# A change to a kernel

A Trainium2 kernel in raw Bass. Each change is traced through the code before it is run; then its result is given, and at the end why.

## The inputs

From the reference program:

~~~python
kernel_name = 'mk_gnn_preln_d4_gnn_r32_c1ab6c'
~~~

The reference program's inputs, by name, type and shape:

~~~text
x: float32 [3125, 128]
src: int32 [103125]
dst: int32 [103125]
edge_type_8: int32 [103125]
L0_gnn_W_root: float32 [128, 128]
L0_gnn_W_rel: float32 [128, 128]
L0_gnn_b_rel: float32 [128]
L0_gnn_gamma: float32 [128]
L0_gnn_beta: float32 [128]
L1_gnn_W_self0: float32 [128, 128]
L1_gnn_W_neigh0: float32 [128, 128]
L1_gnn_b0: float32 [128]
L1_gnn_W_self1: float32 [128, 128]
L1_gnn_W_neigh1: float32 [128, 128]
L1_gnn_b1: float32 [128]
L2_gnn_W_src: float32 [128, 128]
L2_gnn_b_src: float32 [128]
L2_gnn_W_dst: float32 [128, 128]
L2_gnn_b_dst: float32 [128]
L2_gnn_att: float32 [8, 16]
L2_gnn_bias_out: float32 [128]
L2_gnn_ln_gamma: float32 [128]
L2_gnn_ln_beta: float32 [128]
L3_gnn_w1: float32 [8, 128, 128]
L3_gnn_sl1: float32 [128, 128]
L3_gnn_b1: float32 [128]
L3_gnn_w2: float32 [8, 128, 128]
L3_gnn_sl2: float32 [128, 128]
L3_gnn_b2: float32 [128]
~~~

## The kernel

This version passes the check below. Parts that the changes do not touch are left out, as marked.

~~~python
from contextlib import ExitStack
import concourse.bass as bass
from concourse import mybir
F32 = mybir.dt.float32
I32 = mybir.dt.int32
F16 = mybir.dt.float16
B16 = mybir.dt.bfloat16
ALU = mybir.AluOpType
ACT = mybir.ActivationFunctionType
AX = mybir.AxisListType
ENG = mybir.EngineType
P = 128
N = 3125
E = 103125
NT = -(-N // P)
NP = NT * P
LAST = N - (NT - 1) * P
ET = -(-E // P)
U = 13
IT = ET // U
PARTS = ((0, 3), (3, 6), (6, 9), (9, 11), (11, U))
W = 4096 + P
PAIRS = 33
PW = PAIRS * P
PIECES = 2 * ET
PT = U
RING = 3
SEG = 4 * P
R = 8
HEADS = 8
HD = P // HEADS
RW = P + HEADS
NCH = 8
CH = NP // NCH
EPS = 1e-5
BIG = 1e30
STRIDE = 512 - P
BANKS = 8
LASTFIRST = NP - P
HI = NT
WD = 4
CELLS = HI * WD
KT = 7
STEPS_OF = 19
SLOTS = STEPS_OF + 1
EPOCHS = 84
STEPS = EPOCHS * STEPS_OF
QUARTER = STEPS // 4
GROUP = 4
WINDOWS = EPOCHS // GROUP
SPANNED = GROUP * STEPS_OF + 1
CHUNK = 112
CHUNKS = 7
DST = CHUNK * WD
BLOCKS = CHUNK * CHUNKS
assert EPOCHS % GROUP == 0 and STEPS % 4 == 0 and STEPS >= ET + BLOCKS - 1 and KT * P >= BLOCKS
assert BLOCKS * WD >= N and SLOTS % 4 == 0 and SLOTS // 4 * CELLS <= 512
assert PIECES <= PT * P and N + ET + P - 1 <= PW and ET % U == 0 and ET * P >= E and CH * 4 <= 2048
class Lane:
    def __init__(self, eng, sem):
        self.eng, self.sem, self.n = eng, sem, 0
    def after(self, *marks):
        if self.n:
            self.eng.wait_ge(self.sem, self.n)
        for sem, n in marks:
            self.eng.wait_ge(sem, n)
        return self.eng
    def need(self, *marks):
        for sem, n in marks:
            self.eng.wait_ge(sem, n)
        return self.eng
    def did(self, ins):
        ins.then_inc(self.sem, 1)
        self.n += 1
        return (self.sem, self.n)
    def now(self):
        return (self.sem, self.n)
class Dma:
    def __init__(self, sem):
        self.sem, self.n = sem, 0
    def did(self, ins):
        ins.then_inc(self.sem, 16)
        self.n += 16
        return (self.sem, self.n)
    def now(self):
        return (self.sem, self.n)
def build(nc, a, out):
    with ExitStack() as ctx:
        def sem(name):
            return ctx.enter_context(nc.semaphore(name))
        def sb(name, shape, dt=F32):
            return ctx.enter_context(nc.sbuf_tensor(name, shape, dt))
        V = Lane(nc.vector, sem("s_dve"))
        A = Lane(nc.scalar, sem("s_act"))
        T = Lane(nc.tensor, sem("s_pe"))
        G = Lane(nc.gpsimd, sem("s_pool"))
# ... lines 97 to 100 left out
        START = 16
# ... lines 102 to 106 left out
        X = sb("X", [P, NT, P])
        H = sb("H", [P, NT, P])
        trio = sb("trio", [P, 3 * NP])
        HT = trio[:, 0:NP]
# ... lines 111 to 146 left out
        sums = ctx.enter_context(nc.psum_tensor("sums", [P, BANKS * 512], F32))
        pb = [sums[:, i * 512:(i + 1) * 512] for i in range(BANKS)]
        bank = sums[:, :].rearrange("p (j c) -> p j c", c=512)
        def dram(name, shape, dt=F32):
            return nc.dram_tensor(name, shape, dt, kind="Internal").ap()
        adj = dram("adj", [P, (KT * P + SPANNED) * CELLS])
        xs_t, xd_t = dram("xs_t", [NP, RW]), dram("xd_t", [W, RW])
        rel_t = dram("rel_t", [R * NP, P])
# ... lines 155 to 169 left out
        def tmp(stack, name, shape, dt=F32):
            return stack.enter_context(nc.sbuf_tensor(name, shape, dt))
        los = tmp(dense, "edge_lo", [P, EPOCHS, STEPS_OF], F16)
        cells = tmp(dense, "edge_cell", [P, EPOCHS, STEPS_OF], F16)
        iota_lo = tmp(dense, "iota_lo", [P, P, STEPS_OF], F16)
        iota_cell = tmp(dense, "iota_cell", [P, CELLS], F16)
        steprow = tmp(dense, "steprow", [1, EPOCHS, 32], I32)
        dstf = invdeg[:, 4 * P:(4 + KT) * P].rearrange("p (k e) -> p k e", e=P)
# ... lines 178 to 193 left out
        iota_s = tmp(early, "iota_s", [P, STEPS])
        iota_ci = tmp(early, "iota_ci", [P, CELLS], I32)
        pid_i = tmp(early, "pid_i", [P, KT], I32)
        pid = tmp(early, "pid", [P, KT])
# ... lines 198 to 240 left out
        io = G.did(G.after().iota(iota_i[:, :], pattern=[[1, P]], base=0, channel_multiplier=0))
        cio = G.did(G.after().iota(iota_ci[:, :], pattern=[[1, CELLS]], base=1, channel_multiplier=0))
        G.did(G.after().memset(ident[:, :], 0.0))
        idn = G.did(G.after().affine_select(out=ident[:, :], in_=ident[:, :], compare_op=ALU.not_equal, fill=1.0,
# ... lines 245 to 258 left out
        G.did(G.after().tensor_scalar(twice, twice, 1.0, 1.0, ALU.min, ALU.add))
        relled = G.did(G.after().tensor_tensor(relf, dstf[:, :, :],
                                               dstf[:, :, 0:1].to_broadcast([P, KT, P]), ALU.subtract))
        s_seg = Dma(sem("s_segments"))
        nc.sync.wait_ge(*relled)
        s_seg.did(nc.sync.dma_start(rel_tile.rearrange("(k p) e -> p k e", p=P), relf))
        s_seg.did(nc.sync.dma_start(seg_tile[:, 3 * P:SEG].rearrange("(k p) s -> p k s", p=P), twice))
# ... lines 266 to 278 left out
        V.did(V.after().scalar_tensor_tensor(out=starts[:, :], in0=starts[:, :], scalar=float(ET - 1), in1=pid[:, :],
                                             op0=ALU.min, op1=ALU.add))
# ... lines 281 to 289 left out
        def quarters(t):
            return t.rearrange("p (j c) -> p j c", c=QUARTER)
# ... lines 292 to 295 left out
        V.did(V.after().scalar_tensor_tensor(out=digits[:, 0], in0=hi_i[:, 0], scalar=-float(P), in1=srow[:, :, :],
                                             op0=ALU.mult, op1=ALU.add))
# ... lines 298 to 329 left out
        V.did(V.after().tensor_tensor(jr, bs0, b0[:, :].unsqueeze(2).to_broadcast([1, EPOCHS, STEPS_OF]), ALU.subtract))
        V.did(V.after().tensor_scalar(step, jr, float(SLOTS // 4), None, ALU.is_ge))
        for q in (2, 3):
            V.did(V.after().scalar_tensor_tensor(out=step, in0=jr, scalar=float(q * SLOTS // 4), in1=step,
                                                 op0=ALU.is_ge, op1=ALU.add))
        V.did(V.after().tensor_scalar(jr, jr, float(CELLS), None, ALU.mult))
        V.did(V.after().scalar_tensor_tensor(out=step, in0=step, scalar=float(512 - SLOTS // 4 * CELLS), in1=jr,
                                             op0=ALU.mult, op1=ALU.add))
        b0w = b0[:, :].rearrange("p (w g) -> p w g", g=GROUP)
        V.did(V.after().tensor_scalar(b0[:, :], b0[:, :], float(CELLS), None, ALU.mult))
        V.did(V.after().tensor_copy(windowrow[:, :], b0w[:, :, 0]))
        V.did(V.after().tensor_tensor(epochrow[0:1, :, 0:GROUP], b0w,
# ... lines 342 to 347 left out
        V.did(V.after(dsts).scalar_tensor_tensor(out=quarters(rels), in0=quarters(bs[:, :]), scalar=-float(WD),
                                                 in1=bank[:, 4:8, 0:QUARTER], op0=ALU.mult, op1=ALU.add))
        V.did(V.after().tensor_scalar(inside, rels, 0.0, None, ALU.is_ge))
        V.did(V.after().scalar_tensor_tensor(out=inside, in0=rels, scalar=float(WD), in1=inside,
                                             op0=ALU.is_lt, op1=ALU.mult))
        V.did(V.after(looked).scalar_tensor_tensor(out=quarters(rels), in0=bank[:, 0:4, 0:QUARTER], scalar=float(WD),
                                                   in1=quarters(rels), op0=ALU.mult, op1=ALU.add))
        celled = V.did(V.after().scalar_tensor_tensor(out=cells[:, :, :].rearrange("p e k -> p (e k)"), in0=rels,
                                                      scalar=1.0, in1=inside, op0=ALU.add, op1=ALU.mult))
        T.need(idn, s_par.now(), celled)
        for j, n in enumerate(raw):
            tw = T.did(nc.tensor.transpose(pb[4][:, j * P:(j + 1) * P], wraw[n], ident[:, :]))
        A.need(tw)
        for j, n in enumerate(raw):
            A.did(nc.scalar.activation(Wt[n][:, :], pb[4][:, j * P:(j + 1) * P], ACT.Copy))
        wt_ready = A.now()
        last_evac = {b: wt_ready for b in (4, 5, 6, 7)}
        rot = [0]
        def groups(per_bank=4):
            for g in range(0, NT, per_bank):
                b = 4 + rot[0] % 4
                rot[0] += 1
                yield b, list(range(g, min(g + per_bank, NT)))
        def turn(src_tiles, evac, *marks):
            T.need(*marks)
            for b, tiles in groups():
                T.need(last_evac[b])
                for j, t in enumerate(tiles):
                    m = T.did(nc.tensor.transpose(pb[b][:, j * P:(j + 1) * P], src_tiles(t), ident[:, :]))
                last_evac[b] = evac(pb[b][:, 0:len(tiles) * P], tiles, m)
        def product(terms, evac, *marks, per_bank=4, width=P):
            T.need(*marks)
            for b, tiles in groups(per_bank):
                T.need(last_evac[b])
                w = width
                for j, t in enumerate(tiles):
                    for n, (lhs, rhs) in enumerate(terms):
                        m = nc.tensor.matmul(pb[b][:, j * w:(j + 1) * w], lhs[:, t * P:(t + 1) * P], rhs,
                                             start=(n == 0), stop=(n == len(terms) - 1))
                    m = T.did(m)
                last_evac[b] = evac(pb[b][:, 0:len(tiles) * w], tiles, m)
        def tiles_of(arr, tiles):
            return arr[:, tiles[0]:tiles[-1] + 1, :].rearrange("p t d -> p (t d)")
        def cols_of(arr, tiles):
            return arr[:, tiles[0] * P:(tiles[-1] + 1) * P]
        def to(dst, view, func=ACT.Copy):
            def evac(ps, tiles, m):
                A.need(m)
                return A.did(nc.scalar.activation(view(dst, tiles), ps, func))
            return evac
        def add_to_x(ps, tiles, m):
            V.after(m)
            xv = tiles_of(X, tiles)
            return V.did(nc.vector.tensor_tensor(xv, xv, ps, ALU.add))
        def plus_row(dst, row, then=None):
            def evac(ps, tiles, m):
                V.after(m)
                w = row.shape[1]
                rb = row[:, :].unsqueeze(1).to_broadcast([P, len(tiles), w])
                m = V.did(nc.vector.tensor_tensor(dst[:, tiles[0]:tiles[-1] + 1, :],
                                                  ps.rearrange("p (t d) -> p t d", d=w), rb, ALU.add))
                return then(tiles, m) if then else m
            return evac
        def plus_own(ps, tiles, m):
            V.after(m)
            m = V.did(nc.vector.tensor_tensor(tiles_of(H, tiles), ps, tiles_of(B1, tiles), ALU.add))
            A.did(A.after(m).activation(tiles_of(H, tiles), tiles_of(H, tiles), ACT.Relu))
            return m
        def tile_moments(src, tiles):
            V.after()
            for t in tiles:
                m = V.did(nc.vector.bn_stats(halves_of[:, t, :], src[:, t, :]))
            return m
        def join_moments(lo, hi):
            (me, se), (mo, so) = ((halves_of[:, lo:hi, j], halves_of[:, lo:hi, j + 1]) for j in (1, 4))
            twice_mean, diff, var = (st[n][:, lo:hi] for n in ("sum", "diff", "var"))
            V.did(V.after().tensor_tensor(diff, me, mo, ALU.subtract))
            V.did(nc.vector.tensor_tensor(var, se, so, ALU.add))
            V.did(nc.vector.tensor_tensor(twice_mean, me, mo, ALU.add))
            V.did(V.after().scalar_tensor_tensor(out=diff, in0=diff, scalar=P / 4.0, in1=diff, op0=ALU.mult, op1=ALU.mult))
            V.did(V.after().tensor_tensor(var, var, diff, ALU.add))
            m = V.did(V.after().tensor_scalar(var, var, 1.0 / P, EPS, ALU.mult, ALU.add))
            m = A.did(A.after(m).activation(st["sd"][:, lo:hi], var, ACT.Sqrt))
            V.did(V.after(m).reciprocal(st["rstd"][:, lo:hi], st["sd"][:, lo:hi]))
            return V.did(V.after().scalar_tensor_tensor(out=st["shift"][:, lo:hi], in0=twice_mean, scalar=-0.5,
                                                        in1=st["rstd"][:, lo:hi], op0=ALU.mult, op1=ALU.mult))
        def relu_tiles(tiles):
            for t in tiles:
                m = A.did(nc.scalar.activation(H[:, t, :], X[:, t, :], ACT.Relu, bias=st["shift"][:, t:t + 1],
                                               scale=st["rstd"][:, t:t + 1]))
            return m
        def turn_tiles(tiles, m, on_vector=True):
            b = 4 + rot[0] % 4
            rot[0] += 1
            T.need(m, last_evac[b])
            for j, t in enumerate(tiles):
                m = T.did(nc.tensor.transpose(pb[b][:, j * P:(j + 1) * P], H[:, t, :], ident[:, :]))
            if on_vector:
                V.need(m)
                last_evac[b] = V.did(nc.vector.tensor_copy(cols_of(HT, tiles), pb[b][:, 0:len(tiles) * P]))
            else:
                A.need(m)
                last_evac[b] = A.did(nc.scalar.activation(cols_of(HT, tiles), pb[b][:, 0:len(tiles) * P], ACT.Copy))
            return last_evac[b]
        def relu_and_turn(lo, hi, joined):
            A.need(joined)
            for g in range(lo, hi, 4):
                tiles = list(range(g, min(g + 4, hi)))
                m = turn_tiles(tiles, relu_tiles(tiles))
            return m
        s_tab = Dma(sem("s_tab"))
        def slot(t):
            return (rows if t % (2 * U) < U else win)[:, t % U, :]
        def slot_sem(t):
            return (s_row if t % (2 * U) < U else s_odd)[t % U]
        def round_hots(i):
            return (hot, pbc)[i % 2]
        def zeros_into_banks(start, stop):
            for j in range(BANKS):
                w = 1 if stop else 512
                m = nc.tensor.matmul(pb[j][:, 0:w], zeros[:, 0:P], zeros[:, 0:w], start=start, stop=stop)
            return T.did(m)
        def clear_banks():
            T.need(A.now(), V.now())
            return zeros_into_banks(start=True, stop=False)
        def sum_in_banks(table, index, ready):
            hots0, summed0 = cnt[hots_n], cnt[summed_n]
            got0 = {s: cnt[s] for s in (*s_row, *s_odd)}
            def gather_rows_of_tiles():
                nc.gpsimd.wait_ge(*tabled)
                nc.gpsimd.wait_ge(*ready)
                for t in range(ET):
                    nc.gpsimd.wait_ge(summed_n, summed0 + max(0, t - 2 * U + 1))
                    nc.gpsimd.indirect_dma_start(
                        slot(t), None, table[:, :],
                        bass.IndirectOffsetOnAxis(ap=index[:, t:t + 1], axis=0)).then_inc(slot_sem(t), 16)
            def compare_rounds():
                nc.vector.wait_ge(summed_n, summed0)
                for i in range(IT):
                    if i > 1:
                        nc.vector.wait_ge(summed_n, summed0 + (i - 1) * U)
                    for k in range(U):
                        t = i * U + k
                        made = nc.vector.tensor_scalar(round_hots(i)[:, k, :], iota[:, :], rel[:, t:t + 1], None,
                                                       ALU.is_equal)
                    made.then_inc(hots_n, 1)
            def places(i):
                return nc.values_load_multi_w_load_instructions(
                    offrow[0:1, i, 0:U], engines=(ENG.PE,), min_val=0, max_val=BANKS * 512 - P,
                    skip_runtime_bounds_check_because="clamped on the chip")[1]
            def add_tiles():
                nc.tensor.wait_ge(*placed)
                place = places(0)
                for i in range(IT):
                    nc.tensor.wait_ge(hots_n, hots0 + i + 1)
                    for k in range(U):
                        t = i * U + k
                        nc.tensor.wait_ge(slot_sem(t), got0[slot_sem(t)] + 16 * (t // (2 * U) + 1))
                        nc.tensor.matmul(sums[:, bass.ds(place[k], P)], slot(t), round_hots(i)[:, k, :],
                                         start=False, stop=False).then_inc(summed_n, 1)
                    if i < IT - 1:
                        place = places(i + 1)
            gather_rows_of_tiles()
            compare_rounds()
            add_tiles()
            closed = zeros_into_banks(start=False, stop=True)
            cnt[hots_n] += IT
            cnt[summed_n] += ET
            for s in (*s_row, *s_odd):
                cnt[s] += 16 * (IT // 2)
            return closed
        def own_into_banks(w):
            clear_banks()
            for j in range(BANKS):
                lo = j * STRIDE
                n = STRIDE if j < BANKS - 1 else 512
                nc.tensor.matmul(pb[j][:, 0:n], Wt[w][:, :], HT[:, lo:lo + n], start=False, stop=False)
        def fold_bank(j, dst, relu=False, **bias):
            lo, end = j * STRIDE, STRIDE if j < BANKS - 1 else 512
            plain = ACT.Identity if bias else ACT.Copy
            head = dst[:, lo:lo + P]
            A.did(nc.scalar.activation(head, pb[j][:, 0:P], ACT.Relu if relu and j == 0 else plain, **bias))
            m = A.did(nc.scalar.activation(dst[:, lo + P:lo + end], pb[j][:, P:end], ACT.Relu if relu else plain, **bias))
            if j:
                m = V.did(V.after(m).tensor_tensor(head, head, pb[j - 1][:, STRIDE:512], ALU.add))
                if relu:
                    m = V.did(V.after().tensor_scalar(head, head, 0.0, None, ALU.max))
            return m
        def tiles_of_bank(j):
            return list(range(3 * j, 3 * j + 3 if j < BANKS - 1 else NT))
        def turn_bank(j, src, folded, add):
            T.need(folded[j], folded[min(j + 1, BANKS - 1)])
            tiles = tiles_of_bank(j)
            for i, t in enumerate(tiles):
                m = T.did(nc.tensor.transpose(pb[j][:, i * P:(i + 1) * P], src[:, t * P:(t + 1) * P], ident[:, :]))
            last_evac[j] = add(pb[j][:, 0:len(tiles) * P], tiles, m)
            return tiles
        early.close()
        build = ExitStack()
        filled = [tmp(build, f"adj_window{j}", [P, SPANNED * CELLS]) for j in (0, 1)]
        hot_lo = [tmp(build, f"hot_lo{j}", [P, P, STEPS_OF], F16) for j in (0, 1)]
        hot_cell = [tmp(build, f"hot_cell{j}", [P, STEPS_OF, CELLS], F16) for j in (0, 1)]
        G.need(V.now(), T.now(), A.now())
        wiped = [G.did(nc.gpsimd.memset(filled[j][:, :], 0.0)) for j in (0, 1)]
        ehot_n, estep_n, ebuilt_n, eout_n = sem("s_epoch_hots"), sem("s_epoch_steps"), sem("s_epoch_built"), sem("s_epoch_out")
        s_adj = sem("s_adj_stored")
        def compare_epochs():
            V.after()
            for e in range(EPOCHS):
                if e > 1:
                    nc.vector.wait_ge(estep_n, e - 1)
                nc.vector.tensor_tensor(hot_lo[e % 2][:, :, :], iota_lo[:, :, :],
                                        los[:, e, :].unsqueeze(1).to_broadcast([P, P, STEPS_OF]), ALU.is_equal)
                nc.vector.tensor_tensor(hot_cell[e % 2][:, :, :],
                                        iota_cell[:, :].unsqueeze(1).to_broadcast([P, STEPS_OF, CELLS]),
                                        cells[:, e, :].unsqueeze(2).to_broadcast([P, STEPS_OF, CELLS]),
                                        ALU.is_equal).then_inc(ehot_n, 1)
        def count_edges():
            T.need(stepped, A.now())
            for e in range(EPOCHS):
                half = sums[:, (e % 2) * 2048:(e % 2 + 1) * 2048]
                place = nc.values_load_multi_w_load_instructions(
                    steprow[0:1, e, 0:SLOTS], engines=(ENG.PE,), min_val=0, max_val=(SPANNED - 1) * CELLS,
                    skip_runtime_bounds_check_because="made on the chip from counts")[1]
                place = [nc.s_assert_within(v, 0, 2048 - CELLS, skip_runtime_bounds_check_because="made on the chip")
                         for v in place[:STEPS_OF]] + [place[STEPS_OF]]
                if e > 1:
                    nc.tensor.wait_ge(eout_n, e - 1)
                for j in range(4):
                    nc.tensor.matmul(half[:, j * 512:j * 512 + SLOTS // 4 * CELLS], zeros[:, 0:P],
                                     zeros[:, 0:SLOTS // 4 * CELLS], start=True, stop=False)
                nc.tensor.wait_ge(ehot_n, e + 1)
                for k in range(STEPS_OF):
                    m = nc.tensor.matmul(half[:, bass.ds(place[k], CELLS)], hot_lo[e % 2][:, :, k], hot_cell[e % 2][:, k, :],
                                         start=False, stop=False)
                m.then_inc(estep_n, 1)
                if e:
                    nc.tensor.wait_ge(eout_n, e)
                    nc.tensor.matmul(half[:, 0:CELLS], ident[:, :],
                                     filled[(e - 1) // GROUP % 2][:, bass.ds(place[STEPS_OF], CELLS)],
                                     start=False, stop=False)
                for j in range(4):
                    m = nc.tensor.matmul(half[:, j * 512:j * 512 + 1], zeros[:, 0:P], zeros[:, 0:1], start=False, stop=True)
                m.then_inc(ebuilt_n, 1)
        def move_out():
            A.need(stepped)
            for w in range(WINDOWS):
                at = nc.values_load_multi_w_load_instructions(
                    epochrow[0:1, w, 0:GROUP], engines=(ENG.Activation,), min_val=0,
                    max_val=(SPANNED - SLOTS) * CELLS, skip_runtime_bounds_check_because="made on the chip from counts")[1]
                if w < 2:
                    nc.scalar.wait_ge(*wiped[w])
                else:
                    nc.scalar.wait_ge(s_adj, 16 * (w - 1))
                for g in range(GROUP):
                    e = w * GROUP + g
                    nc.scalar.wait_ge(ebuilt_n, e + 1)
                    if e:
                        nc.scalar.wait_ge(eout_n, e)
                    nc.scalar.activation(
                        filled[w % 2][:, bass.ds(at[g], SLOTS * CELLS)].rearrange("p (a c) -> p a c", a=4),
                        bank[:, (e % 2) * 4:(e % 2) * 4 + 4, 0:SLOTS // 4 * CELLS], ACT.Copy).then_inc(eout_n, 1)
        def store_windows():
            nc.sync.wait_ge(*stepped)
            for w in range(WINDOWS):
                first = nc.sync.value_load(windowrow[0:1, w:w + 1], min_val=0, max_val=KT * P * CELLS)
                nc.sync.wait_ge(eout_n, GROUP * (w + 1))
                if w:
                    nc.sync.wait_ge(s_adj, 16 * w)
                nc.sync.dma_start(adj[:, bass.ds(first, SPANNED * CELLS)], filled[w % 2][:, :]).then_inc(s_adj, 16)
        compare_epochs()
        count_edges()
        move_out()
        store_windows()
        V.need(s_x.now())
        tile_moments(X, range(NT))
        joined = join_moments(0, NT)
        T.need((ebuilt_n, EPOCHS), (eout_n, EPOCHS))
        A.need((eout_n, EPOCHS))
        V.need((estep_n, EPOCHS), (eout_n, EPOCHS))
        build.close()
        dense.close()
        dense = ExitStack()
        held = [tmp(dense, f"adj_chunk{j}", [P, CHUNK, HI, WD]) for j in (0, 1)]
        AT = tmp(dense, "sumsT", [P, NP])
        dsum = B1T[:, NP - DST:NP].rearrange("p (b w) -> p b w", w=WD)
        s_held = [Dma(sem("s_chunk0")), Dma(sem("s_chunk1"))]
        nc.sync.wait_ge(s_adj, 16 * WINDOWS)
        nc.sync.wait_ge(eout_n, EPOCHS)
        nc.sync.wait_ge(ehot_n, EPOCHS)
        nc.sync.wait_ge(ebuilt_n, EPOCHS)
        A.need(s_seg.now())
        V.need(s_seg.now())
        def load_chunk(c, b, *marks):
            for mark in marks:
                nc.sync.wait_ge(*mark)
            s_held[b].did(nc.sync.dma_start(held[b][:, :, :, :].rearrange("p b h w -> p (b h w)"),
                                            adj[:, c * CHUNK * CELLS:(c + 1) * CHUNK * CELLS]))
        def aggregate(order, first, tables, drained, evict, beside=None, after=None):
            for n, c in enumerate(order):
                b = (first + n) % 2
                T.need(s_held[b].now(), drained[n % 2])
                ps = pb[n % 2][:, 0:DST]
                for hi in range(HI):
                    m = nc.tensor.matmul(ps.rearrange("p (b w) -> p b w", w=WD), tables[:, hi, :], held[b][:, :, hi, :],
                                         start=(hi == 0), stop=(hi == HI - 1))
                m = T.did(m)
                extra = beside(c, b) if beside else m
                if n + 2 < len(order):
                    load_chunk(order[n + 2], b, m, extra)
                drained[n % 2] = evict(c, ps, m)
                if after:
                    after(n)
            return drained
        def dst_of(t, c):
            return t[:, c * DST:(c + 1) * DST]
        def keep(c, ps, m):
            A.need(m)
            return A.did(nc.scalar.activation(dst_of(AT, c), ps, ACT.Copy))
        def keep_mean(c, ps, m):
            V.need(m)
            return V.did(nc.vector.tensor_tensor(dst_of(AT, c), ps, dst_of(invdeg, c), ALU.mult))
        part = B1T[:, 0:CHUNK // 2 * 12 * WD].rearrange("p (b h w) -> p b h w", h=12, w=WD)
        def degrees(c, b):
            V.after(s_held[b].now())
            for lo in (0, CHUNK // 2):
                hv = held[b][:, lo:lo + CHUNK // 2, :, :]
                V.did(V.after().tensor_tensor(part, hv[:, :, 0:12, :], hv[:, :, 12:24, :], ALU.add))
                V.did(V.after().tensor_tensor(part[:, :, 0:6], part[:, :, 0:6], part[:, :, 6:12], ALU.add))
                V.did(V.after().tensor_tensor(part[:, :, 0:3], part[:, :, 0:3], part[:, :, 3:6], ALU.add))
                for j in (1, 2):
                    V.did(V.after().tensor_tensor(part[:, :, 0], part[:, :, 0], part[:, :, j], ALU.add))
                m = V.did(V.after().tensor_tensor(dsum[:, lo:lo + CHUNK // 2, :], part[:, :, 0], hv[:, :, 24, :], ALU.add))
            T.need(m, V.now())
            t = T.did(nc.tensor.matmul(pb[2][:, 0:DST], ones[:, :], B1T[:, NP - DST:NP],
                                       start=True, stop=True))
            V.did(V.after(t).tensor_scalar(dst_of(invdeg, c), pb[2][:, 0:DST], 1.0, None, ALU.max))
            V.did(V.after().reciprocal(dst_of(invdeg, c), dst_of(invdeg, c)))
            return m
        load_chunk(0, 0)
        load_chunk(1, 1)
        V.did(V.after().memset(AT[:, BLOCKS * WD:NP], 0.0))
        T.need(relu_and_turn(0, NT, joined))
        A.need(V.now())
        drained = aggregate(range(CHUNKS), 0, H, [A.now(), A.now()], keep, degrees)
        load_chunk(0, 1, T.now(), V.now())
        summed = A.now()
        def index_work():
            nc.vector.wait_ge(*s_in.now())
            V.did(V.after().scalar_tensor_tensor(out=relidx[:, 0:ET], in0=srcs[:, 0:ET], scalar=float(R),
                                                 in1=relidx[:, 0:ET], op0=ALU.mult, op1=ALU.add))
            V.did(V.after().tensor_tensor(rel[:, 0:ET], rel[:, 0:ET].bitcast(I32), d0[:, 0:ET], ALU.subtract))
            V.did(V.after().tensor_copy(d0row[0:1, :, 0:U], d0[0:1, 0:ET + U].rearrange("p (i k) -> p i k", k=U)))
            place, firsts = offrow[0:1, :, 0:U], d0row[0:1, :, 0:U]
            V.did(V.after(paired).scalar_tensor_tensor(out=pairrow[0:1, :, 0:U], in0=pairrow[0:1, :, 0:U], scalar=1.0,
                                                       in1=firsts, op0=ALU.mult, op1=ALU.add))
            places_of(place, firsts)
            V.did(V.after().tensor_scalar(pieceidx[:, :], pieceidx[:, :], 1, None, ALU.arith_shift_right))
            V.did(V.after().tensor_tensor(pieceidx[:, :], pieceidx[:, :], pieced[:, :], ALU.add))
            V.did(V.after(numbered, s_last.now()).tensor_copy(paircol[:, :], pair_i))
            for part in (w_sd[:, 0:RW], w_sd[:, RW:2 * RW], b_sd[:, 0:RW], b_sd[:, RW:2 * RW]):
                V.did(V.after(s_par.now()).tensor_tensor(attw[:, :], part[:, 0:P], bfull["L2_att"][:, :], ALU.mult))
                V.did(V.after().tensor_reduce(part[:, P:RW], attw[:, :].rearrange("p (h c) -> p h c", c=HD), AX.X, ALU.add))
                V.did(V.after().tensor_scalar(part[:, P:RW], part[:, P:RW], 0.2, None, ALU.mult))
            t = edge_of["begun"].bitcast(I32)
            V.did(V.after().tensor_tensor(edge_of["ended"], edge_of["ended"].bitcast(I32), t, ALU.add))
            V.did(V.after().tensor_tensor(edge_of["begun"], t, d0[:, 0:ET], ALU.add))
        def places_of(place, firsts):
            V.did(V.after().tensor_scalar(place, firsts, float(STRIDE), None, ALU.is_ge))
            for j in range(2, BANKS):
                V.did(V.after().scalar_tensor_tensor(out=place, in0=firsts, scalar=float(j * STRIDE),
                                                     in1=place, op0=ALU.is_ge, op1=ALU.add))
            V.did(V.after().scalar_tensor_tensor(out=place, in0=place, scalar=float(P),
                                                 in1=firsts, op0=ALU.mult, op1=ALU.add))
            return V.did(V.after().tensor_scalar(place, place, float(BANKS * 512 - P), None, ALU.min))
        def count_tiles(n, g):
            compare = ALU.is_le if n == "begun" else ALU.is_lt
            V.did(V.after().tensor_tensor(under, edge_of[n].unsqueeze(1).to_broadcast([P, 3, ET]),
                                          paircol[:, 3 * g:3 * g + 3].unsqueeze(2).to_broadcast([P, 3, ET]), compare))
            V.did(V.after().tensor_reduce(below[n][:, 3 * g:3 * g + 3], under, AX.X, ALU.add))
        def while_first(n):
            if n == 0:
                index_work()
            elif n < 6:
                count_tiles("begun", 2 * n - 2)
                count_tiles("begun", 2 * n - 1)
        def while_second(n):
            if n == 0:
                count_tiles("begun", 10)
                count_tiles("ended", 10)
            elif n < 6:
                count_tiles("ended", 2 * n - 2)
                count_tiles("ended", 2 * n - 1)
        T.need(summed)
        for c in range(NCH):
            b = 4 + c % 4
            T.need(last_evac[b])
            s = slice(c * CH, (c + 1) * CH)
            nc.tensor.matmul(pb[b][:, 0:CH], Wt["L0_rel"][:, :], AT[:, s], start=True, stop=False)
            m = T.did(nc.tensor.matmul(pb[b][:, 0:CH], Wt["L0_root"][:, :], HT[:, s], start=False, stop=True))
            A.need(m)
            last_evac[b] = A.did(nc.scalar.activation(B1T[:, s], pb[b][:, 0:CH], ACT.Identity,
                                                      bias=bcol["L0_b_rel"][:, 0:1]))
            V.need(last_evac[b])
            V.did(nc.vector.bn_stats(bn_chunks[:, c, :], B1T[:, c * CH:min((c + 1) * CH, N)]))
        mean, var = bn_all[:, 0:1], bn_all[:, 1:2]
        V.did(V.after().bn_aggr(bn_all[:, :], bn_chunks[:, :, :].rearrange("p c s -> p (c s)")))
        m = V.did(V.after().tensor_scalar(var, var, EPS, None, ALU.add))
        m = A.did(A.after(m).activation(bn["sd"][:, :], var, ACT.Sqrt))
        V.did(V.after(m).reciprocal(bn["rstd"][:, :], bn["sd"][:, :]))
        V.did(V.after().tensor_tensor(bn["scale"][:, :], bn["rstd"][:, :], bcol["L0_gamma"][:, :], ALU.mult))
        V.did(V.after().scalar_tensor_tensor(out=bn["shift"][:, :], in0=mean, scalar=-1.0, in1=bn["scale"][:, :],
                                             op0=ALU.mult, op1=ALU.mult))
        m = V.did(V.after().tensor_tensor(bn["shift"][:, :], bn["shift"][:, :], bcol["L0_beta"][:, :], ALU.add))
        A.need(m, T.now())
        used = T.now()
        joined = []
        for b, tiles in groups():
            m = A.did(nc.scalar.activation(cols_of(HT, tiles), cols_of(B1T, tiles), ACT.Relu, bias=bn["shift"][:, 0:1],
                                           scale=bn["scale"][:, 0:1]))
            T.need(m, last_evac[b])
            for j, t in enumerate(tiles):
                m = T.did(nc.tensor.transpose(pb[b][:, j * P:(j + 1) * P], HT[:, t * P:(t + 1) * P], ident[:, :]))
            last_evac[b] = add_to_x(pb[b][:, 0:len(tiles) * P], tiles, m)
            tile_moments(X, tiles)
            if tiles[-1] in (15, NT - 1):
                joined.append(join_moments(0 if tiles[-1] == 15 else 16, tiles[-1] + 1))
        V.need(T.now())
        relu_and_turn(0, 16, joined[0])
        h = relu_and_turn(16, NT, joined[1])
        T.need(h)
        h = A.now()
        V.need(h)
        edge_of = {"begun": B1T[:, 0:ET], "ended": B1T[:, ET:2 * ET]}
        under = B1T[:, 2 * ET:2 * ET + 3 * ET // 2].bitcast(B16).rearrange("p (g t) -> p g t", g=3)
        pair_i = B1T[:, NP - PAIRS:NP].bitcast(I32)
        G.need(h)
        G.did(G.after().iota(edge_of["begun"].bitcast(I32), pattern=[[1, ET]], base=0, channel_multiplier=0))
        numbered = G.did(G.after().iota(pair_i, pattern=[[P, PAIRS]], base=0, channel_multiplier=1))
        nc.sync.wait_ge(*h)
        s_one = Dma(sem("s_scale_ones"))
        for lo, n in ((0, P), (P, P), (2 * P, PW * HEADS // P - 2 * P)):
            s_one.did(nc.sync.dma_start(scale_t.rearrange("(a b) h -> a (b h)", b=P // HEADS)[lo:lo + n, :], ones[0:n, :]))
        s_tab.did(nc.sync.dma_start(xd_t[NP:NP + P, 0:P], ones[:, :]))
        s_tab.did(nc.sync.dma_start(xd_t[NP:NP + P, P:RW], ones[:, 0:HEADS]))
        s_last = Dma(sem("s_tile_last"))
        s_last.did(nc.sync.dma_start(edge_of["ended"].bitcast(I32), a["dst_last"].to_broadcast([P, ET])))
        T.need(h)
        drained = aggregate((6, 0, 1, 2, 3, 4, 5), 0, H, [A.now(), A.now()], keep_mean, after=while_first)
        mean = V.now()
        load_chunk(0, 1, T.now())
        def products(tiles, neighbours, own):
            b = 4 + rot[0] % 4
            rot[0] += 1
            T.need(last_evac[b])
            for j, t in enumerate(tiles):
                nc.tensor.matmul(pb[b][:, j * P:(j + 1) * P], AT[:, t * P:(t + 1) * P], Wt[neighbours][:, :],
                                 start=True, stop=False)
                m = T.did(nc.tensor.matmul(pb[b][:, j * P:(j + 1) * P], HT[:, t * P:(t + 1) * P], Wt[own][:, :],
                                           start=False, stop=True))
            return b, m
# ... lines 809 to 824 left out
        def next_rows(tiles, mark):
            T.need(mark)
            b, m = products(tiles, "L1_n1", "L1_s1")
            last_evac[b] = add_to_x(pb[b][:, 0:len(tiles) * P], tiles, m)
            tile_moments(X, tiles)
        def second_products(n):
            kept.append(V.now())
            while_second(n)
            if n:
                next_rows(summed_tiles[n - 1], kept[n - 1])
# ... lines 835 to 843 left out
        HOTS = (RING + 2) * U * RW
# ... lines 845 to 852 left out
        KH = U * HEADS
# ... lines 854 to 872 left out
        def node_rows(tiles, turned):
            T.need(turned)
            for t in tiles:
                b = 2 + t % 2
                T.need(*([last_row[b]] if b in last_row else []))
                m = T.did(nc.tensor.matmul(pb[b][:, 0:2 * RW], HT[:, t * P:(t + 1) * P], w_sd[:, :], start=True, stop=True))
                last_row[b] = m = plus_row(both, b_sd)(pb[b][:, 0:2 * RW], [t], m)
# ... lines 880 to 905 left out
        V.did(V.after().scalar_tensor_tensor(out=pairrel[:, :], in0=pairrel[:, :], scalar=1.0, in1=whole[:, :],
                                             op0=ALU.add, op1=ALU.mult))
# ... lines 908 to 918 left out
        KEPT = (512 - P) // U
        QUART = U * P // 4
        spread = pb[1][:, 0:QUART]
        rel_halves = rel_tile[0:ET, :].rearrange("t e -> (t e)").rearrange("(q w) -> q w", w=2 * QUART)
        def rel_columns(r):
            n = min(KEPT, IT - r) * U
            return nc.scalar.activation(pb[0][:, 0:n], rel[:, r * U:r * U + n], ACT.Copy)
        reled = A.did(rel_columns(0))
        tables_stored = s_tab.now()
        wiped = V.did(V.after(T.now()).memset(pairs, 0.0))
        flag_n, first_n = sem("s_flags_spread"), sem("s_begins_copied")
        edge_n, lt_n, bt_n, num_n = sem("s_edge_sums"), sem("s_logitsT"), sem("s_alphaT"), sem("s_weighted_sums")
# ... lines 931 to 938 left out
        STORED = (0, 16, 32, 48, 56, IT)
        NPARTS = len(PARTS)
        def gather_round_rows():
            nc.gpsimd.wait_ge(*tables_stored)
            for r in range(IT):
                if r >= RING:
                    nc.gpsimd.wait_ge(msg_n, r - RING + 1)
                for c, (lo, hi) in enumerate(PARTS):
                    for k in range(lo, hi):
                        t = r * U + k
                        nc.gpsimd.indirect_dma_start(
                            rows[r % RING][:, k * RW:(k + 1) * RW], None, xs_t[:, :],
                            bass.IndirectOffsetOnAxis(ap=srcs[:, t:t + 1], axis=0)).then_inc(s_rows[r % RING][c], 16)
# ... lines 952 to 966 left out
        def store_ends(lo, hi):
            nc.sync.wait_ge(alpha_n, hi)
            for h in range(HEADS):
                s_ends.did(nc.sync.dma_start(piece_t[h, lo * U:hi * U, :].rearrange("(i k) s -> k i s", k=U),
                                             ends[h * U:(h + 1) * U, lo:hi, :]))
        def feed_rounds():
            nc.sync.wait_ge(*s_seg.now())
            nc.sync.wait_ge(*tables_stored)
            for r in range(IT):
                load_round(r)
                if r - 1 in STORED[1:-1]:
                    store_ends(STORED[STORED.index(r - 1) - 1], r - 1)
            store_ends(STORED[-2], IT)
# ... lines 980 to 995 left out
        def turn_alphas(r):
            nc.tensor.wait_ge(alpha_n, r + 1)
            nc.tensor.transpose(pb[4][:, P:P + KH], alpha[:, :], ident[0:KH, 0:KH]).then_inc(bt_n, 1)
        def spread_rels(r, j):
            q = 2 * r + j // 2
            if j % 2 == 0:
                nc.tensor.wait_ge(s_relrow[q % 3], 16 * (q // 3 + 1))
            if r or j:
                nc.tensor.wait_ge(hotT_n, 4 * r + j)
            nc.tensor.matmul(spread, onerow[:, :], relrow[:, q % 3, j % 2 * QUART:(j % 2 + 1) * QUART],
                             start=True, stop=True).then_inc(spread_n, 1)
        def spread_flags(r):
            nc.tensor.wait_ge(s_flag[r % 2], 16 * (r // 2 + 1))
            nc.tensor.matmul(pb[5][0:KH, 0:SEG], heads[:, :, :].rearrange("k h j -> k (h j)"), flags[:, r % 2, :],
                             start=True, stop=True).then_inc(flag_n, 1)
        def turn_logits(r):
            nc.tensor.wait_ge(lg_n, NPARTS * (r + 1))
            nc.tensor.matmul(pb[4][0:KH, 0:P], line[:, :], ident[:, :], start=True, stop=False)
            nc.tensor.matmul(pb[4][0:KH, 0:P], lgs[:, :], ident[:, :], start=False, stop=True).then_inc(lt_n, 1)
        def add_edges():
            T.need(reled, wiped)
            for r in (0, 1):
                for j in range(4):
# ... lines 1019 to 1051 left out
        def sum_messages(r, c):
            q = NPARTS * r + c
            if c == 0:
                nc.tensor.wait_ge(hot_n, r + 1)
                nc.tensor.wait_ge(msg_n, r + 1)
            if q > 1:
                nc.tensor.wait_ge(out_n, (q - 2) // NPARTS * U + PARTS[(q - 2) % NPARTS][1])
            lo, hi = PARTS[c]
            for k in range(lo, hi):
                m = nc.tensor.matmul(pb[6 + q % 2][:, (k - lo) * P:(k - lo + 1) * P], msg[:, k * P:(k + 1) * P],
                                     hot[r % 2][:, k * P:(k + 1) * P], start=True, stop=True)
            m.then_inc(num_n, 1)
        def positive_part(r, c):
            lo, hi = PARTS[c]
            q = NPARTS * r + c
            nc.scalar.wait_ge(edge_n, q + 1)
            if r:
                nc.scalar.wait_ge(lg_n, q - NPARTS + 1)
            ev = pb[2 + q % 2][:, 0:(hi - lo) * RW].rearrange("p (k d) -> p k d", d=RW)
            nc.scalar.activation(line[:, :].rearrange("p (h k) -> p k h", k=U)[:, lo:hi, :], ev[:, :, P:RW], ACT.Copy)
            nc.scalar.activation(rl[:, c, 0:(hi - lo) * P].rearrange("p (k d) -> p k d", d=P), ev[:, :, 0:P],
                                 ACT.Relu, scale=0.8).then_inc(rl_n, 1)
        def put_sums(r, c, at):
            lo, hi = PARTS[c]
            q = NPARTS * r + c
            nc.scalar.wait_ge(num_n, q + 1)
            for k in range(lo, hi):
                if r or k:
                    nc.scalar.wait_ge(out_n, r * U + k)
                nc.scalar.activation(pairs[:, bass.ds(at[k], P)], pb[6 + q % 2][:, (k - lo) * P:(k - lo + 1) * P],
                                     ACT.Copy).then_inc(out_n, 1)
        def move_rounds():
            A.need(wiped)
            positive_part(0, 0)
            positive_part(0, 1)
# ... lines 1087 to 1115 left out
        def turned_hots(r, j):
            nc.vector.wait_ge(spread_n, 4 * r + j + 1)
            if r > 1 and j == 0:
                nc.vector.wait_ge(edge_n, NPARTS * (r - 1))
            nc.vector.tensor_scalar(hotT[r % 2][:, j * QUART:(j + 1) * QUART], spread, paircol[:, 0:1], None,
                                    ALU.is_equal).then_inc(hotT_n, 1)
# ... lines 1122 to 1134 left out
        def messages(r):
            nc.vector.wait_ge(bt_n, r + 1)
            av = pb[4][:, P:P + KH].rearrange("p (h k) -> p k h", k=U).unsqueeze(3).to_broadcast([P, U, HEADS, HD])
            nc.vector.tensor_tensor(msg.rearrange("p (k h c) -> p k h c", h=HEADS, c=HD),
                                    rows[r % RING].rearrange("p (k d) -> p k d", d=RW)[:, :, 0:P]
                                    .rearrange("p k (h c) -> p k h c", c=HD),
                                    av, ALU.mult).then_inc(msg_n, 1)
# ... lines 1142 to 1224 left out
        def halves(v):
            return v.rearrange("h (t s) -> h t s", s=2)
# ... lines 1227 to 1231 left out
        for g in range(0, PAIRS, 4):
            js = range(g, min(g + 4, PAIRS))
            b = g // 4 % 4
            T.need(*([praw_in[b]] if b in praw_in else []))
            for j in js:
                m = nc.tensor.transpose(pb[b][:, (j - g) * P:(j - g + 1) * P], pairs[:, j * P:(j + 1) * P], ident[:, :])
# ... lines 1238 to 1260 left out
        m = V.did(V.after().tensor_tensor(ppart[:, :], ppart[:, :], pb[4][:, 0:KH], ALU.mult))
        nc.gpsimd.wait_ge(*m)
        nc.gpsimd.wait_ge(*s_one.now())
        s_put = Dma(sem("s_scale_put"))
        for j in range(PT):
            s_put.did(nc.gpsimd.indirect_dma_start(
                scale_t[:, :], bass.IndirectOffsetOnAxis(ap=pieceidx[:, j:j + 1], axis=0),
                ppart[:, j * HEADS:(j + 1) * HEADS], None))
# ... lines 1269 to 1290 left out
        def add_to_h(ps, tiles, m):
            V.after(m)
            hv = tiles_of(H, tiles)
            return V.did(nc.vector.tensor_tensor(hv, hv, ps, ALU.add))
# ... lines 1295 to 1302 left out
        def normed_rows(tiles):
            for t in tiles:
                m = A.did(nc.scalar.activation(H[:, t, :], H[:, t, :], ACT.Identity, bias=st["shift"][:, t:t + 1],
                                               scale=st["rstd"][:, t:t + 1]))
            return m
        def gamma_and_beta(tiles, normed):
            hv = H[:, tiles[0]:tiles[-1] + 1, :]
            gamma, beta = (bfull[n][:, :].unsqueeze(1).to_broadcast([P, len(tiles), P])
                           for n in ("L2_ln_gamma", "L2_ln_beta"))
            V.did(V.need(normed).tensor_tensor(hv, hv, gamma, ALU.mult))
            return V.did(V.after().tensor_tensor(hv, hv, beta, ALU.add))
        def plus_gelu(tiles, gelued):
            xv = tiles_of(X, tiles)
            V.did(V.need(gelued).tensor_tensor(xv, xv, tiles_of(H, tiles), ALU.add))
            tile_moments(X, tiles)
# ... lines 1318 to 1329 left out
        def scaled_rows(tiles):
            V.after()
            for t in tiles:
                m = V.did(nc.vector.tensor_scalar(H[:, t, :], X[:, t, :], st["rstd"][:, t:t + 1], st["shift"][:, t:t + 1],
                                                  ALU.mult, ALU.add))
            return m
        def relu_columns(n):
            b = 4 + n % 4
            T.need(scaled[n], last_evac[b])
            for j, t in enumerate(fours[n]):
                m = T.did(nc.tensor.transpose(pb[b][:, j * P:(j + 1) * P], H[:, t, :], ident[:, :]))
            A.need(m)
            last_evac[b] = A.did(nc.scalar.activation(cols_of(HT, fours[n]), pb[b][:, 0:len(fours[n]) * P], ACT.Relu))
            turned.append(last_evac[b])
# ... lines 1344 to 1348 left out
        def columns_turned(t):
            T.need(turned[t // 4])
            if t % 4 == 0 and t // 4 + 2 < len(fours):
                relu_columns(t // 4 + 2)
                if t // 4 + 3 < len(fours):
                    scaled.append(scaled_rows(fours[t // 4 + 3]))
# ... lines 1355 to 1360 left out
        def relation_tables(weights, columns_of):
            T.need(weights)
            for t in range(NT):
                sl = t % len(stage)
                columns_of(t)
                for half in (0, 1):
# ... lines 1367 to 1372 left out
                    if half == 0:
                        A.need(m, s_rt[sl].now())
                        last_evac[b] = ma = A.did(nc.scalar.activation(dst, pb[b][:, :], ACT.Copy))
                    else:
                        V.need(m, s_rt[sl].now())
                        last_evac[b] = mv = V.did(nc.vector.tensor_copy(dst, pb[b][:, :]))
# ... lines 1379 to 1382 left out
            for s in s_rt[1:]:
                nc.gpsimd.wait_ge(*s.now())
            V.need(s_rt[1].now(), s_rt[3].now())
            return s_rt[0].now()
# ... lines 1387 to 1414 left out
def kernel(**inputs):
# ... lines 1416 to 1424 left out
    def by_tile(v, fill):
        return np.concatenate([v, np.full((KT * P - ET) * P, fill, v.dtype)]).reshape(KT, P, P).transpose(1, 0, 2)
# ... lines 1427 to 1440 left out
    aps = {n: nc.dram_tensor("in_" + n, v.shape, mybir.dt.from_np(v.dtype), kind="ExternalInput").ap()
           for n, v in arrays.items()}
    out = nc.dram_tensor("out", (N, P), F32, kind="ExternalOutput").ap()
# ... lines 1444 to 1447 left out
~~~

## The check

Each version is built for the chip and then run in the instruction-level simulator with its race detector on. The run must end, and the outputs must be finite and agree with the reference within bounds. A version can fail by a data race, a semaphore race, a deadlock, NaN or inf, wrong values, a read of memory that it has not written, or a refusal by the build. The simulator fills memory that was never written with NaN and refuses most reads of bytes that still belong to an earlier tile. The race detector takes semaphore waits and drains, with what follows from them, as order. Queue order serves between TensorE's matmuls and transposes, except in the row-tile case below; on another engine it does not order a compute instruction's write after an earlier compute instruction's read, whatever the distance. It also counts as data races, when nothing orders them, two engines on one PSUM bank and 32-partition quadrant, reads included; two matmuls from different row tiles of one tiling mode into one bank and quadrant; and two Pool instructions in which different Q7 cores both read or both write the same 16 partitions, the cores being counted from each operand's start partition. A wait on an engine's compute instruction covers its earlier compute instructions. Most reads of SBUF or PSUM bytes last written under another tensor's name are refused, padding included.

## Change 1, to the kernel above

~~~diff
--- before.py
+++ after.py
@@ -548,7 +548,7 @@
         hot_lo = [tmp(build, f"hot_lo{j}", [P, P, STEPS_OF], F16) for j in (0, 1)]
         hot_cell = [tmp(build, f"hot_cell{j}", [P, STEPS_OF, CELLS], F16) for j in (0, 1)]
         G.need(V.now(), T.now(), A.now())
-        wiped = [G.did(nc.gpsimd.memset(filled[j][:, :], 0.0)) for j in (0, 1)]
+        wiped = [G.did(nc.gpsimd.memset(filled[j][:, SLOTS * CELLS * (1 - j):], 0.0)) for j in (0, 1)]
         ehot_n, estep_n, ebuilt_n, eout_n = sem("s_epoch_hots"), sem("s_epoch_steps"), sem("s_epoch_built"), sem("s_epoch_out")
         s_adj = sem("s_adj_stored")
         def compare_epochs():
@@ -595,12 +595,14 @@
                 at = nc.values_load_multi_w_load_instructions(
                     epochrow[0:1, w, 0:GROUP], engines=(ENG.Activation,), min_val=0,
                     max_val=(SPANNED - SLOTS) * CELLS, skip_runtime_bounds_check_because="made on the chip from counts")[1]
-                if w < 2:
-                    nc.scalar.wait_ge(*wiped[w])
-                else:
+                if w == 1:
+                    nc.scalar.wait_ge(*wiped[1])
+                elif w:
                     nc.scalar.wait_ge(s_adj, 16 * (w - 1))
                 for g in range(GROUP):
                     e = w * GROUP + g
+                    if e == 1:
+                        nc.scalar.wait_ge(*wiped[0])
                     nc.scalar.wait_ge(ebuilt_n, e + 1)
                     if e:
                         nc.scalar.wait_ge(eout_n, e)
~~~

### Trace

1. Hunk 1: `filled[j][:, SLOTS * CELLS * (1 - j):]` narrows the memset of `filled[0]`; `filled[1]` (j = 1) starts at 0 and stays whole. Hunk 2: in `move_out`, window 0 loses its wait at the window's head, `w == 1` still waits `wiped[1]`, later windows still wait `s_adj`, and `wiped[0]` is now awaited at `e == 1`. Touched: SBUF `filled[0]`, semaphore `s_pool`, Activation queue.

2. Numbers. NT = 25, so HI = 25 and CELLS = 100. SLOTS = 20, so SLOTS * CELLS = 2000. SPANNED = 77, so each window has 7700 fp32 columns. The memset of `filled[0]` now covers columns 2000..7699, and that of `filled[1]` covers 0..7699. The start at byte 8000 is 4-byte aligned and Pool writes only SBUF, so the operand is legal.

3. Who writes columns 0..1999 of `filled[0]`? Epoch 0 writes `bass.ds(at[0], SLOTS * CELLS)` from `bank[:, 0:4, 0:500]`, which is 4 x 500 = 2000 columns with no gap. `windowrow` copies `b0w[:, :, 0]`, and `epochrow` is made from `b0w` by a tensor_tensor whose second half is left out. The bound (77 - 20) * 100 = 5700, which is three epochs of 19 blocks, fits only window-relative offsets, so at[0] = 0. The gap in the memset is exactly epoch 0's write.

4. Are the 2000 source columns written? Four matmuls with `start=True` put zeros into 0:500 of each bank before the edge matmuls, so every value copied is finite.

5. Does epoch 0's Activation write collide with the still-running memset? Columns 0..1999 against 2000..7699 are disjoint bytes. No order is needed between them, provided the detector uses the run-time offset, as an instruction-level simulation would.

6. Epoch 1 on PE: it waits `eout_n >= 1`, then reads `filled[0]` at `place[STEPS_OF]`, 100 columns. That wait no longer implies `wiped[0]`. Epoch 1's first block lies at most 19 blocks past epoch 0's, one per step at most, so the offset is at most 1900 and the read ends at column 2000. It stays inside epoch 0's output, under the name `filled[0]`.

7. Epoch 1 on Activation: at[1] can be up to 1900, so the write reaches column 3900 and overlaps the memset. `if e == 1: nc.scalar.wait_ge(*wiped[0])` precedes it. Epochs 2 and 3 follow it, and each waits `eout_n >= e`. Epoch 4 on PE reads `filled[0]` up to column 7699 after `eout_n >= 4`; Activation's fourth increment comes after its `wiped[0]` wait, so the memset is covered.

8. Store of window 0: SP waits `eout_n >= 4`, which likewise implies `wiped[0]`, and reads all 7700 columns. Columns beyond epoch 3's write are the memset's zeros. Window 1 (e = 4..7) waits `wiped[1]`, which is whole. Window 2 reuses `filled[0]` after `s_adj >= 16`; the last window, w = 20, waits 16 * 19 = 304. Those paths are unaltered.

9. The removed wait also carried `G.need(V.now(), T.now(), A.now())`, which protects bytes freed by `early.close()`. Does epoch 0's Activation write still follow the older users? It waits `ebuilt_n >= 1`. PE reached that after `T.need(stepped, A.now())` and `ehot_n >= 1`; Vector issued that hot after `V.after()` in `compare_epochs`, which waits for every earlier Vector instruction. PE's own earlier work is covered by the wait on its instruction. All three marks are replaced.

10. Pool itself: bytes 0..7999 probably fall over the first early tensors. Pool's `cio` iota feeds Activation and the pid-type values feed Vector, and the waits of both order them. Any Pool read or DMA there known only to Pool would lie in lines left out; none is printed.

11. Deadlock or semaphore trouble? Pool's memsets wait only on marks older than the epochs, so `wiped[0]` arrives regardless of epoch 0. `s_pool` is incremented by Pool alone, in FIFO, and wait values remain n and n + 1. The Activation queue blocking at e = 1 holds nothing Pool needs.

12. Nothing found fails. The riskiest access is PE's epoch 1 read of `filled[0]` without the memset ordered; its end at column 2000 and `nc.tensor.wait_ge(eout_n, e)` close it. The forecast is a pass, with residual doubt over hidden users of the early bytes.

Verdict before the run: it passes the check (chance of passing: 85 in 100).

### Result

The version failed with a data race.

~~~text
RaceCondition: Single-core race (core 0)
WRITE(adj_window0) without proper synchronization with prior op READ(dst_rows) which is Pool instruction #15, but this WRITE is only synchronized with Pool instructions through #11.
Prior Instruction I-122 :  PL TensorCopy wait:S[s_pool]>=9 out=[dt.float32@trio_set+6912:[[9600, 128], [1, 896]]] in=[dt.int32@dst_rows_set:[[896, 128], [1, 896]]]  update:S[s_pool]++1
Current Instruction I-15039 : ACT Activation out=[dt.float32@adj_window0_set:R[Activation_tmp_15037][[7700, 128], [1, 2000]]] in=[dt.float32@sums_set:[[4096, 128], [512, 4], [1, 500]], 0, 1, 0] func=ActivationFunctionType.Copy  update:S[s_epoch_out]++1
~~~

## Trying a fix

The message says that Activation's first epoch copy, `out` 2000 columns of `adj_window0`, is not ordered after Pool's TensorCopy, instruction #15, which reads `dst_rows`. That copy waits `s_pool` >= 9; the current write knows Pool only through #11. Evidently `dst_rows`, declared in left-out lines and likely freed by `early.close()`, shares those bytes. Before the change, `nc.scalar.wait_ge(*wiped[0])` at window 0 counted a memset increment later than all earlier Pool work. Moving it to `e == 1` removed that order from epoch 0. Step 9 follows the Vector, PE and Activation marks only; step 10 looks for Pool readers but finds none printed. A repair can make Activation wait for Pool's early work without the memsets. `G.now()`, taken just before `wiped`, names exactly that. The other engines' first accesses to `filled[0]` follow `eout_n`, so one wait serves them.

~~~diff
--- before.py
+++ after.py
@@ -549,4 +549,5 @@
         hot_cell = [tmp(build, f"hot_cell{j}", [P, STEPS_OF, CELLS], F16) for j in (0, 1)]
         G.need(V.now(), T.now(), A.now())
+        A.need(G.now())
         wiped = [G.did(nc.gpsimd.memset(filled[j][:, SLOTS * CELLS * (1 - j):], 0.0)) for j in (0, 1)]
         ehot_n, estep_n, ebuilt_n, eout_n = sem("s_epoch_hots"), sem("s_epoch_steps"), sem("s_epoch_built"), sem("s_epoch_out")
~~~

`A.need(G.now())` makes Activation wait for every Pool increment before the two memsets, #15's included, so epoch 0 writes reused bytes only after their readers. Pool's earlier work cannot depend on later Activation work, so no cycle arises, and no tensor or count is added. The remaining risk is a hidden fault: a nonzero first offset, or the detector treating the run-time range as overlapping the shortened memset. Both look unlikely from the printed bounds. Chance of passing: 88 in 100.

The patched version passed the check.

The run confirms that ordering Activation after Pool's earlier work closes the race; it was not run on a chip. `A.need(G.now())` cures the fault and leaves both memsets free to overlap epoch 0. It may also wait for Pool work after the reader. That `early.close()` frees the bytes remains a guess at left-out lines. "The other engines' first accesses" holds for PE and SP only: Pool's memset waits for no `eout_n`.

## Why change 1 failed

The deciding rule is the check's: overlapping accesses on two engines, at least one of them a write, need order made by semaphores. Before the change, `wiped[0]` at window 0 gave it. The Trainium skill likewise says that engines run independently and meet only through semaphores, so a chip has the same missing order. Whether output there would be corrupted was not tried.

The trace in hindsight. Step 10 came to the fault and passed over it: "Any Pool read or DMA there known only to Pool would lie in lines left out; none is printed." That is true of the copy, but it was treated as residual doubt, when the missing text called for a Pool mark before the first new write. Its guess at which tensors lie in those bytes was also unchecked.

Step 9 was incomplete. The marks of Vector, PE and Activation are replaced as it says, but "All three marks are replaced" leaves out a fourth: Pool's own work before the memset, which the early `wiped[0]` wait alone gave Activation in full. Step 5 compared the new write only with the memset's columns, not with earlier Pool work on the same bytes, so "No order is needed between them" did not settle the write.

Step 12 was therefore wrong to forecast a pass and to call PE's epoch 1 read the riskiest access; that was epoch 0's Activation write. The column arithmetic of steps 2, 3, 6 and 7 agrees with the pass of the patched version, which keeps the shortened memset and the late wait.

To carry over. When a wait on a memset is delayed or its range trimmed in a buffer that reuses freed space, check what else the wait ordered: earlier reads and writes of the old bytes, by the memset's engine and by the engines it had waited for, need another path to the first new write.
